# A change to a kernel

A Trainium2 kernel in Tile for eight cores. Each change is traced through the code before it is run; then its result is given, and at the end why.

## The inputs

From the reference program:

~~~python
kernel_name = 'mk_xattn_ffn_d1_seqx_r8_1ece05'
~~~

The reference program's inputs, by name, type and shape, before any split over the cores:

~~~text
x: bfloat16 [16, 256, 128]
ctx_768: bfloat16 [16, 64, 96]
L0_xattn_Wq: bfloat16 [128, 128]
L0_xattn_bq: bfloat16 [128]
L0_xattn_Wk: bfloat16 [96, 128]
L0_xattn_bk: bfloat16 [128]
L0_xattn_Wv: bfloat16 [96, 128]
L0_xattn_bv: bfloat16 [128]
L0_xattn_Wo: bfloat16 [128, 128]
L0_xattn_bo: bfloat16 [128]
L0_ffn_gate_w: bfloat16 [64, 128]
L0_ffn_gate_bias: bfloat16 [64]
L0_ffn_eg_w: bfloat16 [64, 64, 128]
L0_ffn_eu_w: bfloat16 [64, 64, 128]
L0_ffn_ed_w: bfloat16 [64, 128, 64]
L0_ffn_sg_w: bfloat16 [128, 128]
L0_ffn_su_w: bfloat16 [128, 128]
L0_ffn_sd_w: bfloat16 [128, 128]
~~~

## The kernel

This version passes the check below.

~~~python
import contextlib
import ml_dtypes
import numpy as np
import concourse.bass as bass
from concourse import mybir
from concourse.libnrt import PhysicalAddress, get_dma_mask_from_physical, logical_to_physical_core_id
BF = mybir.dt.bfloat16
F32 = mybir.dt.float32
I32 = mybir.dt.int32
ACT = mybir.ActivationFunctionType
ALU = mybir.AluOpType
AX = mybir.AxisListType
ENG = mybir.EngineType
RG = [list(range(8))]
SHARD = ("core_a", "core_b", "hbm")
SCALE = 1.0 / float(np.sqrt(8.0))
NFIX = 8
NLATE = 32 - NFIX
POOL = (0, 1, 3)
LIMIT = 60.0
SAFE = "the value is a sum of one-hot products with a table of valid offsets"
def input_shard_spec():
    return {
        "x": (SHARD, None, None),
        "ctx_768": (SHARD, None, None),
        "L0_ffn_eg_w": (SHARD, None, None),
        "L0_ffn_eu_w": (SHARD, None, None),
        "L0_ffn_ed_w": (SHARD, None, None),
    }
C_ID, C_SEL, C_ONE, C_M4, C_IO, C_TL, C_TU, C_EC, C_H, C_END = 0, 128, 384, 448, 452, 516, 580, 644, 646, 662
def _consts():
    c = np.zeros((128, C_END), np.float32)
    c[:, C_ID : C_ID + 128] = np.eye(128)
    for r in range(4):
        for hh in range(4):
            pp, s2 = divmod(hh, 2)
            o = C_SEL + pp * 128 + s2 * 64
            c[32 * r + hh, o : o + 64] = -1.0
    for p in range(128):
        s2 = p // 64
        for pp in range(2):
            o = C_ONE + pp * 32 + pp * 16 + s2 * 8
            c[p, o : o + 8] = 1.0
        c[p, C_M4 + (p % 32) // 8] = 1.0
        c[p, C_H + p // 8] = 1.0
    c[:, C_IO : C_IO + 64] = np.arange(64)[None]
    e = np.arange(64)
    c[:64, C_TL : C_TL + 64] = e[None, :] < e[:, None]
    c[:64, C_TU : C_TU + 64] = e[:, None] < e[None, :]
    c[:64, C_EC] = 128 * e
    c[:, C_EC + 1] = 1.0
    return c.astype(ml_dtypes.bfloat16)
def bc(ap, dim, n):
    shape = list(ap.shape)
    shape[dim] = n
    return ap.broadcast_to(shape)
def kernel(tc, ins, outs):
    nc = tc.nc
    out = outs[0]
    const_d = nc.inline_tensor(_consts(), name="kconst")
    x, ctx = ins["x"], ins["ctx_768"]
    with tc.sbuf_pool(name="sb", bufs=1) as sb:
        nc.scalar.preload_act_table_set("natural_log_exp_and_others")
        xs = sb.tile([128, 2, 2, 128], BF, name="xs")
        gu_raw = sb.tile([128, 8, 128], BF, name="gu_raw")
        d_raw = sb.tile([128, 8, 64], BF, name="d_raw")
        ctx_s = sb.tile([128, 96], BF, name="ctx_s")
        cst = sb.tile([128, C_END], BF, name="cst")
        wq = sb.tile([128, 128], BF, name="wq")
        wk = sb.tile([96, 128], BF, name="wk")
        wv = sb.tile([96, 128], BF, name="wv")
        wo = sb.tile([128, 128], BF, name="wo")
        bqk = sb.tile([128, 2], BF, name="bqk")
        rows = sb.tile([1, 2, 128], BF, name="rows")
        sh_raw = sb.tile([128, 3, 128], BF, name="sh_raw")
        gw_raw = sb.tile([64, 128], BF, name="gw_raw")
        gb = sb.tile([128, 64], BF, name="gb")
        gbc = sb.tile([64, 1], BF, name="gbc")
        sp = nc.sync.dma_start
        sp(out=xs[:].rearrange("p b j h -> p b (j h)"), in_=x.rearrange("b (p j) h -> p b (j h)", j=2))
        sp(out=cst[:], in_=const_d[:, :])
        sp(out=ctx_s[:], in_=ctx.rearrange("b s c -> (b s) c"))
        sp(out=wk[:], in_=ins["L0_xattn_Wk"][:, :])
        sp(out=bqk[:, 1:2], in_=ins["L0_xattn_bk"].rearrange("(p o) -> p o", o=1))
        sp(out=wq[:], in_=ins["L0_xattn_Wq"][:, :])
        sp(out=bqk[:, 0:1], in_=ins["L0_xattn_bq"].rearrange("(p o) -> p o", o=1))
        sp(out=gu_raw[0:64], in_=ins["L0_ffn_eg_w"].rearrange("e i h -> i e h"))
        sp(out=gu_raw[64:128], in_=ins["L0_ffn_eu_w"].rearrange("e i h -> i e h"))
        sp(out=d_raw[:], in_=ins["L0_ffn_ed_w"].rearrange("e h i -> h e i"))
        sp(out=wv[:], in_=ins["L0_xattn_Wv"][:, :])
        sp(out=rows[:, 0], in_=ins["L0_xattn_bv"].rearrange("(o p) -> o p", o=1))
        sp(out=rows[:, 1], in_=ins["L0_xattn_bo"].rearrange("(o p) -> o p", o=1))
        sp(out=wo[:], in_=ins["L0_xattn_Wo"][:, :])
        sp(out=gw_raw[:], in_=ins["L0_ffn_gate_w"][:, :])
        for i, n in enumerate(("sg", "su", "sd")):
            sp(out=sh_raw[:, i], in_=ins[f"L0_ffn_{n}_w"][:, :])
        nc.gpsimd.dma_start(out=gb[:], in_=bc(ins["L0_ffn_gate_bias"].rearrange("(o e) -> o e", o=1), 0, 128))
        nc.gpsimd.dma_start(out=gbc[:], in_=ins["L0_ffn_gate_bias"].rearrange("(p o) -> p o", o=1))
        ident = cst[:, C_ID : C_ID + 128]
        eps = sb.tile([128, 1], F32, name="eps")
        nc.vector.memset(eps[:], 1e-5)
        zer = sb.tile([128, 512], BF, name="zer")
        nc.vector.memset(zer[:], 0.0)
        ones1 = sb.tile([1, 128], BF, name="ones1")
        nc.vector.memset(ones1[:], 1.0)
        vbd = sb.tile([128, 2, 8, 32], BF, name="vbd")
        nc.vector.memset(vbd[:], 0.0)
        combT = sb.tile([128, 512], BF, name="combT")
        nc.vector.memset(combT[64:128], 0.0)
        ex = sb.tile([128, NFIX, 2, 64], BF, name="ex")
        nc.vector.memset(ex[64:128], 0.0)
        prm2 = sb.tile([128, 48], BF, name="prm2")
        nc.vector.memset(prm2[64:128], 0.0)
        biasp = sb.tile([128, 64], F32, name="biasp")
        my_gu = sb.tile([128, 1024], BF, name="my_gu")
        my_d = sb.tile([128, 1024], BF, name="my_d")
        all_gu = sb.tile([128, 8, 1024], BF, name="all_gu")
        all_d = sb.tile([128, 8, 1024], BF, name="all_d")
        w_gu = sb.tile([128, NFIX, 2, 2, 64], BF, name="w_gu")
        w_gul = sb.tile([128, NLATE, 2, 2, 64], BF, name="w_gul")
        w_d = sb.tile([128, NFIX, 128], BF, name="w_d")
        w_dl = sb.tile([128, NLATE, 128], BF, name="w_dl")
        shT = sb.tile([128, 448], BF, name="shT")
        x2h = sb.tile([128, 512], BF, name="x2h")
        res = sb.tile([128, 512], BF, name="res")
        got = [sb.tile([128, 512], BF, name=f"got{r}") for r in range(1, 8)]
        cnt_i = sb.tile([1, 2], I32, name="cnt_i")
        late_i = sb.tile([1, 48], I32, name="late_i")
        rank = sb.tile([64, 1], F32, name="rank")
        agu = all_gu[:].rearrange("p r f -> p (r f)")
        ad = all_d[:].rearrange("p r f -> p (r f)")
        def gather_gu(w, off, j, s2):
            return nc.gpsimd.tensor_copy(w[:, j, :, s2], agu[:, bass.ds(off, 128)].rearrange("p (g i) -> p g i", g=2))
        def gather_d(w, off, j, s2):
            ps = slice(64 * s2, 64 * s2 + 64)
            return nc.gpsimd.tensor_copy(w[ps, j], ad[ps, bass.ds(off, 128)])
        with tc.psum_pool(name="px", bufs=1) as px, tc.sbuf_pool(name="sm", bufs=1) as sm, tc.manual_schedule(engines={ENG.PE, ENG.Activation, ENG.DVE, ENG.SP, ENG.Pool}):
            def ring(shape, dt, name):
                return px.tile(shape, dt, name=name, tag="s", bufs=4)
            def one(tag, shape, dt, name):
                return px.tile(shape, dt, name=name, tag=tag, bufs=1)
            V, A, T = nc.vector, nc.scalar, nc.tensor
            x2 = px.tile([128, 4, 128], F32, name="x2")
            x2f = x2[:].rearrange("p t h -> p (t h)")
            def half(b):
                return slice(256 * b, 256 * b + 256)
            def ln_tiles(n, name):
                return [sb.tile([128, n] + sfx, F32, name=k + name) for k, sfx in (("st", [6]), ("mv", [2]), ("rs", []))]
            def rstd(rs, mv):
                A.activation(rs[:], mv[:, :, 1], ACT.Ln, bias=eps[:])
                A.activation(rs[:], rs[:], ACT.Exp, scale=-0.5)
            def warm(tag, n, cols=512):
                junk = one(tag, [128, 512], F32, "junk")
                for _ in range(n):
                    T.matmul(junk[:, 0:cols], zer[:, 0:128], zer[:, 0:cols], start=True, stop=True)
            warm("moe", 6)
            T.matmul(x2f, ident, xs[:].rearrange("p b j h -> p (b j h)"), start=True, stop=True, skip_group_check=True)
            ln1 = [ln_tiles(2, f"a{b}") for b in range(2)]
            xn = sb.tile([128, 4, 128], BF, name="xn")
            xT = sb.tile([128, 512], BF, name="xT")
            qT = sb.tile([128, 512], BF, name="qT")
            kbd = sb.tile([128, 2, 4, 64], BF, name="kbd")
            for b in range(2):
                st, mv, rs = ln1[b]
                for j in range(2):
                    V.bn_stats(st[:, j], xs[:, b, j])
                for j in range(2):
                    V.bn_aggr(mv[:, j], st[:, j])
                rstd(rs, mv)
                if b == 0:
                    cT_ps = one("r", [96, 128], BF, "cT_ps")
                    T.transpose(cT_ps[:], ctx_s[:], ident)
                    cT = sb.tile([96, 2, 2, 64], BF, name="cT")
                    V.tensor_copy(cT[:], bc(cT_ps[:].rearrange("c (b s) -> c b s", b=2).unsqueeze(2), 2, 2))
                    k_ps = one("c", [128, 2, 64], F32, "k_ps")
                    T.matmul(k_ps[:], wk[:], cT[:, :, 0], start=True, stop=True)
            for b in range(2):
                st, mv, rs = ln1[b]
                for j in range(2):
                    V.tensor_scalar(xn[:, 2 * b + j], xs[:, b, j], mv[:, j, 0:1], rs[:, j : j + 1], ALU.subtract, ALU.mult)
            warm("moe", 3)
            kT = sb.tile([128, 2, 64], BF, name="kT")
            A.activation(kT[:], k_ps[:], ACT.Identity, bias=bqk[:, 1:2])
            for b in range(2):
                xT_ps = ring([128, 256], BF, "xT_ps")
                for j in range(2):
                    T.transpose(xT_ps[:, 128 * j : 128 * j + 128], xn[:, 2 * b + j], ident)
                V.tensor_copy(xT[:, half(b)], xT_ps[:])
                warm("moe", 1, 256)
                q_ps = ring([128, 256], F32, "q_ps")
                T.matmul(q_ps[:], wq[:], xT[:, half(b)], start=True, stop=True)
                A.activation(qT[:, half(b)], q_ps[:], ACT.Identity, bias=bqk[:, 0:1])
                V.tensor_tensor(kbd[:, b], bc(kT[:, b].unsqueeze(1), 1, 4), bc(cst[:, C_M4 : C_M4 + 4].unsqueeze(2), 2, 64), ALU.mult)
            pT = sb.tile([128, 2, 4, 2, 256], BF, name="pT")
            def scores_T(b, r, m=None):
                rr = slice(32 * r, 32 * r + 32)
                e_ps = ring([128, 2, 256], F32, "e_ps")
                for pp in range(2):
                    T.matmul(e_ps[:, pp], kbd[rr, b, 2 * pp : 2 * pp + 2].rearrange("p h k -> p (h k)"), qT[rr, half(b)], start=True, stop=m is None, tile_position=(32 * r, 0))
                    if m is not None:
                        T.matmul(e_ps[:, pp], cst[rr, C_SEL + 128 * pp : C_SEL + 128 * pp + 128], m[rr, half(b)], start=False, stop=True, tile_position=(32 * r, 0))
                A.activation(pT[:, b, r], e_ps[:], ACT.Exp, scale=SCALE)
            for r in range(4):
                scores_T(0, r)
            gbf = sb.tile([64, 1], F32, name="gbf")
            r_gt = sb.tile([64, 64], F32, name="r_gt")
            r_eq = sb.tile([64, 64], F32, name="r_eq")
            prm = sb.tile([64, 64], BF, name="prm")
            ix_i = sb.tile([1, 64], I32, name="ix_i")
            rk = sb.tile([64, 1], F32, name="rk")
            qk_m = sb.tile([128, 2], F32, name="qk_m")
            qk_b = sb.tile([128, 1], BF, name="qk_b")
            bnd = sb.tile([1, 1], F32, name="bnd")
            bnd_i = sb.tile([1, 1], I32, name="bnd_i")
            tp = one("moe", [128, 8, 128], BF, "tp")
            for e in range(8):
                T.transpose(tp[:, e], gu_raw[:, e], ident)
                if e % 4 == 3:
                    scores_T(1, e // 4)
            V.tensor_reduce(qk_m[:, 1:2], kT[:].rearrange("p b s -> p (b s)"), AX.X, ALU.max, apply_absolute_value=True)
            V.tensor_reduce(qk_m[:, 0:1], qT[:], AX.X, ALU.max, apply_absolute_value=True)
            V.tensor_tensor(qk_b[:], qk_m[:, 0:1], qk_m[:, 1:2], ALU.mult)
            V.tensor_copy(my_gu[:], tp[:].rearrange("p e f -> p (e f)"))
            bd_ps = one("r", [1, 16], F32, "bd_ps")
            T.matmul(bd_ps[:], qk_b[:], cst[:, C_H : C_H + 16], start=True, stop=True)
            v_ps = one("c", [128, 2, 128], F32, "v_ps")
            for b in range(2):
                T.matmul(v_ps[:, b], cT[:, b].rearrange("c u s -> c (u s)"), wv[:], start=True, stop=False)
                T.matmul(v_ps[:, b], ones1[:], rows[:, 0], start=False, stop=True)
                scores_T(1, 2 + b)
            V.tensor_reduce(bnd[:], bd_ps[:], AX.X, ALU.max)
            V.tensor_scalar(bnd_i[:], bnd[:], LIMIT / SCALE, None, ALU.is_gt)
            for b in range(2):
                vv = v_ps[:, b].rearrange("k (r q d) -> k r q d", r=4, q=4)
                vb = vbd[:, b].rearrange("k p c -> k (p c)").rearrange("k (r z) -> k r z", r=4)
                for s2 in range(2):
                    ps = slice(64 * s2, 64 * s2 + 64)
                    for pp in range(2):
                        o = pp * 48 + s2 * 8
                        V.tensor_copy(vb[ps, :, o : o + 8], vv[ps, :, 2 * pp + s2])
            warm("moe", 2)
            _, (big,) = nc.values_load_multi_w_load_instructions(bnd_i[0:1, 0:1], min_val=0, max_val=1, skip_runtime_bounds_check_because=SAFE)
            with tc.If(big > 0):
                m_sb = sb.tile([128, 4, 4, 32], BF, name="m_sb")
                mT = sb.tile([128, 512], BF, name="mT")
                V.memset(m_sb[:], 0.0)
                for b in range(2):
                    for r in range(4):
                        rr = slice(32 * r, 32 * r + 32)
                        s_ps = ring([128, 2, 256], F32, "s_ps")
                        for j in range(2):
                            t = 2 * b + j
                            T.matmul(s_ps[:, j], qT[rr, 128 * t : 128 * t + 128], kbd[rr, b].rearrange("p h k -> p (h k)"), start=True, stop=True, tile_position=(32 * r, 0))
                        V.tensor_reduce(m_sb[:, 2 * b : 2 * b + 2, r, 0:4], s_ps[:].rearrange("p j (h k) -> p j h k", h=4), AX.X, ALU.max)
                    mT_ps = one("r", [128, 256], BF, "mT_ps")
                    for j in range(2):
                        T.transpose(mT_ps[:, 128 * j : 128 * j + 128], m_sb[:, 2 * b + j].rearrange("p r c -> p (r c)"), ident)
                    A.copy(mT[:, half(b)], mT_ps[:])
                    for r in range(4):
                        scores_T(b, r, mT)
            at = sb.tile([128, 512], BF, name="at")
            rd = sb.tile([128, 512], F32, name="rd")
            xn2 = sb.tile([128, 4, 128], BF, name="xn2")
            ln2 = [ln_tiles(2, f"b{b}") for b in range(2)]
            hold = {}
            def attend_mm(b):
                od_ps = one("c" if b == 0 else "moe", [128, 2, 256], F32, "od_ps")
                for pp in range(2):
                    for r in range(4):
                        T.matmul(od_ps[32 * r : 32 * r + 32, 1], cst[:, C_ONE + 32 * pp : C_ONE + 32 * pp + 32], pT[:, b, r, pp], start=(pp == 0), stop=(pp == 1), tile_position=(0, 32 * r))
                for pp in range(2):
                    for r in range(4):
                        T.matmul(od_ps[32 * r : 32 * r + 32, 0], vbd[:, b, 2 * r + pp], pT[:, b, r, pp], start=(pp == 0), stop=(pp == 1), tile_position=(0, 32 * r))
                A.activation(rd[:, half(b)], od_ps[:, 1], ACT.Ln)
                A.activation(rd[:, half(b)], rd[:, half(b)], ACT.Exp, scale=-1.0)
                return od_ps
            def attend(b, od_ps):
                V.tensor_tensor(at[:, half(b)], od_ps[:, 0], rd[:, half(b)], ALU.mult)
            def x2_add(b):
                for t in (2 * b, 2 * b + 1):
                    T.matmul(x2[:, t], at[:, 128 * t : 128 * t + 128], wo[:], start=False, stop=True, skip_group_check=True)
            def ln2_stats(b, rd_1=None):
                st, mv, rs = ln2[b]
                for j in range(2):
                    V.bn_stats(st[:, j], x2[:, 2 * b + j])
                for j in range(2):
                    V.bn_aggr(mv[:, j], st[:, j])
                if rd_1 is not None:
                    rd_1()
                rstd(rs, mv)
            def xn2_op(b, j):
                _, mv, rs = ln2[b]
                V.tensor_scalar(xn2[:, 2 * b + j], x2[:, 2 * b + j], mv[:, j, 0:1], rs[:, j : j + 1], ALU.subtract, ALU.mult)
            V.tensor_copy(gbf[:], gbc[:])
            V.tensor_scalar(r_gt[:], gb[0:64], gbf[:], None, ALU.is_gt)
            V.scalar_tensor_tensor(r_eq[:], gb[0:64], gbf[:], cst[0:64, C_TL : C_TL + 64], ALU.is_equal, ALU.mult)
            V.tensor_tensor(r_eq[:], r_eq[:], r_gt[:], ALU.add)
            V.tensor_reduce(rank[:], r_eq[:], AX.X, ALU.add)
            V.tensor_scalar(prm[:], cst[0:64, C_IO : C_IO + 64], rank[:], None, ALU.is_equal)
            with tc.collective(replica_groups=RG, shared_outs=[all_gu[:], all_d[:]], sems=2) as cc:
                cc.remote_dma_broadcast_einops(all_gu[:], my_gu[:], remote_sem=cc.sems[0], repeat="R p f -> S p R f")
                od = [attend_mm(0)]
                for t in range(4):
                    T.matmul(x2[:, t], ones1[:], rows[:, 1], start=False, stop=True, skip_group_check=True)
                attend(0, od[0])
                od.append(attend_mm(1))
                x2_add(0)
                tp2 = one("r", [128, 8, 128], BF, "tp2")
                for e in range(8):
                    for s2 in range(2):
                        T.transpose(tp2[64 * s2 : 64 * s2 + 64, e], d_raw[:, e], ident)
                ln2_stats(0, rd_1=lambda: attend(1, od[1]))
                V.tensor_copy(my_d[:], tp2[:].rearrange("p e f -> p (e f)"))
                x2_add(1)
                xn2_op(0, 0)
                xn2_op(0, 1)
                ln2_stats(1)
                A.preload_act_table_set("silu_and_others")
                sT_ps = one("c", [128, 448], BF, "sT_ps")
                for i in range(3):
                    T.transpose(sT_ps[:, 128 * i : 128 * i + 128], sh_raw[:, i], ident)
                T.transpose(sT_ps[:, 384:448], gw_raw[:], cst[0:64, C_ID : C_ID + 64])
                ix_ps = one("r", [1, 64], F32, "ix_ps")
                T.matmul(ix_ps[:], cst[0:64, C_EC : C_EC + 1], prm[:], start=True, stop=True)
                warm("r", 1)
                V.tensor_copy(shT[:], sT_ps[:])
                V.tensor_copy(ix_i[:], ix_ps[:])
                V.tensor_scalar(biasp[:], gb[:], 0.5, None, ALU.add)
                V.tensor_scalar(rk[:], rank[:], float(2 * NFIX), None, ALU.is_ge)
                cc.remote_dma_broadcast_einops(all_d[:], my_d[:], remote_sem=cc.sems[1], repeat="R p f -> S p R f")
                cc.wait_inc(cc.sems[0], 16, acquire=[all_gu[:]])
                cc.wait_inc(cc.sems[1], 16, acquire=[all_d[:]])
            nc.gpsimd.tensor_copy(ex[0:64], bc(prm[:, 0 : 2 * NFIX].rearrange("p (j s) -> p j s", s=2).unsqueeze(3), 3, 64))
            th = sb.tile([128, 4, 64], F32, name="th")
            sc = sb.tile([128, 4, 64], F32, name="sc")
            gm = sb.tile([128, 4, 8], F32, name="gm")
            g8 = sb.tile([128, 4, 8], F32, name="g8")
            gk = sb.tile([128, 4, 8], F32, name="gk")
            ms = sb.tile([128, 4, 64], F32, name="ms")
            t8 = sb.tile([128, 4, 8], F32, name="t8")
            ssum = sb.tile([128, 4], F32, name="ssum")
            rsum = sb.tile([128, 4], F32, name="rsum")
            sel = sb.tile([128, 4, 64], F32, name="sel")
            comb = sb.tile([128, 4, 64], BF, name="comb")
            x2T = [None, None]
            def bt(b):
                return slice(2 * b, 2 * b + 2)
            def to_h(b):
                x2T[b] = ring([128, 256], BF, "x2T_ps")
                for j in range(2):
                    T.transpose(x2T[b][:, 128 * j : 128 * j + 128], xn2[:, 2 * b + j], ident)
            def logits(b):
                V.tensor_copy(x2h[:, half(b)], x2T[b][:])
                lg = one("c" if b == 0 else "moe", [128, 2, 64], F32, "lg")
                for j in range(2):
                    t = 2 * b + j
                    T.matmul(lg[:, j], x2h[:, 128 * t : 128 * t + 128], shT[:, 384:448], start=True, stop=True)
                A.activation(th[:, bt(b)], lg[:], ACT.Tanh, scale=0.5)
            def r_sc(b):
                V.scalar_tensor_tensor(sc[:, bt(b)], th[:, bt(b)], 0.5, bc(biasp[:].unsqueeze(1), 1, 2), ALU.mult, ALU.add)
            def r_gm(b):
                V.tensor_reduce(gm[:, bt(b)], sc[:, bt(b)].rearrange("p t (g e) -> p t g e", g=8), AX.X, ALU.max)
            def r_g8(b):
                for t in (2 * b, 2 * b + 1):
                    V.max(g8[:, t], gm[:, t])
            def r_gk(b):
                V.tensor_tensor(gk[:, bt(b)], gm[:, bt(b)], bc(g8[:, bt(b), 3:4], 2, 8), ALU.is_ge)
            def r_ms(b):
                V.tensor_tensor(ms[:, bt(b)].rearrange("p t (g e) -> p (t g) e", g=8), sc[:, bt(b)].rearrange("p t (g e) -> p (t g) e", g=8), bc(gk[:, bt(b)].rearrange("p t g -> p (t g)").unsqueeze(2), 2, 8), ALU.mult)
            def r_t8(b):
                for t in (2 * b, 2 * b + 1):
                    V.max(t8[:, t], ms[:, t])
            def r_sum(b):
                V.tensor_reduce(ssum[:, bt(b)], t8[:, bt(b), 0:6], AX.X, ALU.add)
            def r_sel(b):
                for t in (2 * b, 2 * b + 1):
                    V.scalar_tensor_tensor(sel[:, t], ms[:, t], t8[:, t, 5:6], ms[:, t], ALU.is_ge, ALU.mult)
            def r_eps(b):
                V.tensor_scalar(ssum[:, bt(b)], ssum[:, bt(b)], 1e-8, None, ALU.add)
            def r_rec(b):
                V.reciprocal(rsum[:, bt(b)], ssum[:, bt(b)])
            def r_comb(b):
                for t in (2 * b, 2 * b + 1):
                    V.tensor_scalar(comb[:, t], sel[:, t], rsum[:, t : t + 1], None, ALU.mult)
            def r_combT(b):
                cbT_ps = one("r", [64, 256], BF, "cbT_ps")
                for j in range(2):
                    T.transpose(cbT_ps[:, 128 * j : 128 * j + 128], comb[:, 2 * b + j], ident)
                V.tensor_copy(combT[0:64, half(b)], cbT_ps[:])
            s_sb = [sm.tile([128, 512], BF, name=f"s_sb{i}") for i in range(NFIX + 2)]
            u_sb = [sm.tile([128, 512], BF, name=f"u_sb{i}") for i in range(NFIX + 1)]
            su_sb = [sm.tile([128, 512], BF, name=f"su_sb{i}") for i in range(NFIX)]
            c_sb = [sm.tile([128, 512], BF, name=f"c_sb{i}") for i in range(2)]
            sc_sb = [sm.tile([128, 512], BF, name=f"sc_sb{i}") for i in range(2)]
            h_sb = sm.tile([128, 2, 512], BF, name="h_sb")
            h_sh = sm.tile([128, 512], BF, name="h_sh")
            g_t, u_t, c_t = {}, {}, {}
            def wgu(w, j, g):
                return w[:, j, g].rearrange("p s i -> p (s i)")
            def s_of(j):
                return s_sb[NFIX if j < 0 else j][:]
            def gu_mm(j, t, g):
                t[j] = ring([128, 512], F32, "gu_ps")
                T.matmul(t[j][:], shT[:, 128 * g : 128 * g + 128] if j < 0 else wgu(w_gu, j, g), x2h[:], start=True, stop=True)
            def g_mm(j):
                gu_mm(j, g_t, 0)
            def u_mm(j):
                gu_mm(j, u_t, 1)
            def silu(j):
                A.activation(s_of(j), g_t[j][:], ACT.Silu)
            def pre(j):
                g_mm(j)
                u_mm(j)
                silu(j)
                A.copy(u_sb[j if j >= 0 else NFIX][:], u_t[j][:])
                if j < 0:
                    nc.gpsimd.tensor_tensor(h_sh[:], u_sb[NFIX][:], s_of(j), ALU.mult)
                elif j in POOL:
                    nc.gpsimd.tensor_tensor(su_sb[j][:], u_sb[j][:], s_of(j), ALU.mult)
            def cmb(j):
                c_t[j] = one("moe" if j % 2 else "c", [128, 512], F32, "c_ps")
                T.matmul(c_t[j][:], ex[:, j].rearrange("p s f -> p (s f)"), combT[:], start=True, stop=True)
            def hid(j):
                if j not in POOL:
                    V.tensor_tensor(su_sb[j][:], u_sb[j][:], s_of(j), ALU.mult)
                V.tensor_tensor(h_sb[:, j % 2], c_t[j][:], su_sb[j][:], ALU.mult)
            def down(j):
                for t in range(4):
                    h = (h_sh[:] if j < 0 else h_sb[:, j % 2])[:, 128 * t : 128 * t + 128]
                    T.matmul(x2[:, t], h, shT[:, 256:384] if j < 0 else w_d[:, j], start=False, stop=True, skip_group_check=True)
            _, offs_po = nc.values_load_multi_w_load_instructions(ix_i[0:1, 0 : 2 * NFIX], engines=[ENG.Pool], min_val=0, max_val=63 * 128, skip_runtime_bounds_check_because=SAFE)
            for s in range(2 * NFIX):
                gather_gu(w_gu, offs_po[s], s // 2, s % 2)
            to_h(0)
            logits(0)
            xn2_op(1, 0)
            xn2_op(1, 1)
            to_h(1)
            r_sc(0)
            logits(1)
            r_gm(0)
            pre(-1)
            for s in range(NFIX):
                gather_d(w_d, offs_po[s], s // 2, s % 2)
            r_g8(0)
            r_sc(1)
            r_gk(0)
            r_gm(1)
            r_ms(0)
            r_g8(1)
            pre(0)
            r_t8(0)
            r_gk(1)
            r_sum(0)
            r_ms(1)
            r_sel(0)
            r_eps(0)
            r_t8(1)
            r_rec(0)
            pre(1)
            for s in range(NFIX, 2 * NFIX):
                gather_d(w_d, offs_po[s], s // 2, s % 2)
            r_sum(1)
            r_comb(0)
            r_sel(1)
            r_eps(1)
            r_rec(1)
            r_combT(0)
            r_comb(1)
            pre(2)
            r_combT(1)
            lt = one("r", [64, 64], F32, "lt")
            act_f = sb.tile([64, 1], F32, name="act_f")
            act_b = sb.tile([64, 1], BF, name="act_b")
            pos = sb.tile([64, 1], F32, name="pos")
            for t in range(4):
                T.matmul(lt[:, 0:1], comb[:, t], cst[:, C_EC + 1 : C_EC + 2], start=(t == 0), stop=(t == 3))
            cmb(0)
            cmb(1)
            V.scalar_tensor_tensor(act_f[:], lt[:, 0:1], 0.0, rk[:], ALU.is_gt, ALU.mult)
            V.tensor_copy(act_b[:], act_f[:])
            hid(0)
            pre(3)
            lp = one("r", [64, 64], F32, "lp")
            T.matmul(lp[:, 0:1], cst[0:64, C_TU : C_TU + 64], act_b[:], start=True, stop=True)
            V.tensor_copy(pos[:], lp[:, 0:1])
            V.tensor_scalar(prm2[0:64], cst[0:64, C_IO : C_IO + 48], pos[:], act_f[:], ALU.is_equal, ALU.mult)
            for j in range(1, NFIX):
                if j + 1 < NFIX:
                    cmb(j + 1)
                if j + 3 < NFIX:
                    pre(j + 3)
                if j == 1:
                    li = one("r", [1, 64], F32, "li")
                    T.matmul(li[:, 0:48], cst[0:64, C_EC : C_EC + 1], prm2[0:64], start=True, stop=True)
                    T.matmul(li[:, 48:49], act_b[:], cst[0:64, C_EC + 1 : C_EC + 2], start=True, stop=True)
                    down(-1)
                hid(j)
                if j == 1:
                    V.tensor_scalar(cnt_i[:, 0:1], li[:, 48:49], 1.0, None, ALU.max)
                    V.tensor_copy(late_i[:], li[:, 0:48])
                down(j - 1)
            gp, up, cp = [None] * 2, [None] * 2, [None] * 2
            for i in range(2):
                gp[i], up[i] = ring([128, 512], F32, "g_l"), ring([128, 512], F32, "u_l")
                cp[i] = one("moe" if i else "c", [128, 512], F32, "c_l")
            sl = s_sb[NFIX:]
            s_w, s_pe, s_a, s_v, s_x2, s_done = (tc.alloc_semaphore(n) for n in ("s_w", "s_pe", "s_a", "s_v", "s_x2", "s_done"))
            fin = [t[:] for t in (w_dl, w_gul, w_d, x2h, combT, all_gu, all_d, prm2, x2, res, h_sb, cnt_i, late_i, *gp, *up, *cp, *sl, *c_sb, *sc_sb)]
            with tc.tile_critical(name="late", done={(s_done, 1): fin}):
                _, (n,) = nc.values_load_multi_w_load_instructions(cnt_i[0:1, 0:1], min_val=1, max_val=48, skip_runtime_bounds_check_because=SAFE)
                regs = {}
                def late_pair(k):
                    b = k % 2
                    if k % 8 == 0:
                        _, v = nc.values_load_multi_w_load_instructions(late_i[0:1, 2 * k : 2 * k + 16], engines=[ENG.Pool], min_val=0, max_val=63 * 128, skip_runtime_bounds_check_because=SAFE)
                        regs.update({2 * k + i: v[i] for i in range(16)})
                    gather_gu(w_gul, regs[2 * k], k, 0)
                    gather_gu(w_gul, regs[2 * k + 1], k, 1).then_inc(s_w, 1)
                    gather_d(w_dl, regs[2 * k], k, 0).then_inc(s_w, 1)
                    nc.gpsimd.wait_ge(s_w, 3 * k + 2)
                    gather_d(w_dl, regs[2 * k + 1], k, 1).then_inc(s_w, 1)
                    nc.gpsimd.wait_ge(s_w, 3 * k + 3)
                    nc.tensor.wait_ge(s_w, 3 * k + 1)
                    if k >= 2:
                        nc.tensor.wait_ge(s_a, 2 * k - 2)
                    nc.tensor.matmul(gp[b][:], wgu(w_gul, k, 0), x2h[:], start=True, stop=True).then_inc(s_pe, 1)
                    for s2 in range(2):
                        m = nc.tensor.matmul(cp[b][64 * s2 : 64 * s2 + 64], bc(prm2[:, 2 * k + s2 : 2 * k + s2 + 1], 1, 64), combT[:], start=True, stop=True, tile_position=(0, 64 * s2))
                    m.then_inc(s_pe, 1)
                    if k >= 2:
                        nc.tensor.wait_ge(s_v, 2 * k - 2)
                    nc.tensor.matmul(up[b][:], wgu(w_gul, k, 1), x2h[:], start=True, stop=True).then_inc(s_pe, 1)
                    if k:
                        nc.tensor.wait_ge(s_w, 3 * k)
                        nc.tensor.wait_ge(s_v, 2 * k)
                        for t in range(4):
                            nc.tensor.matmul(x2[:, t], h_sb[:, 1 - b, 128 * t : 128 * t + 128], w_dl[:, k - 1], start=False, stop=True, skip_group_check=True)
                    else:
                        down(NFIX - 1)
                    nc.scalar.wait_ge(s_pe, 3 * k + 1)
                    if k >= 2:
                        nc.scalar.wait_ge(s_v, 2 * k - 3)
                    nc.scalar.activation(sl[b][:], gp[b][:], ACT.Silu).then_inc(s_a, 1)
                    nc.scalar.wait_ge(s_pe, 3 * k + 2)
                    nc.scalar.copy(c_sb[b][:], cp[b][:]).then_inc(s_a, 1)
                    nc.vector.wait_ge(s_a, 2 * k + 2)
                    nc.vector.tensor_tensor(sc_sb[b][:], sl[b][:], c_sb[b][:], ALU.mult).then_inc(s_v, 1)
                    nc.vector.wait_ge(s_v, 2 * k + 1)
                    nc.vector.wait_ge(s_pe, 3 * k + 3)
                    nc.vector.tensor_tensor(h_sb[:, b], up[b][:], sc_sb[b][:], ALU.mult).then_inc(s_v, 1)
                def last_down(k):
                    nc.tensor.wait_ge(s_w, 3 * k + 3)
                    nc.tensor.wait_ge(s_v, 2 * k + 2)
                    for t in range(4):
                        m = nc.tensor.matmul(x2[:, t], h_sb[:, k % 2, 128 * t : 128 * t + 128], w_dl[:, k], start=False, stop=True, skip_group_check=True)
                    m.then_inc(s_x2, 1)
                    nc.vector.wait_ge(s_x2, 1)
                    nc.vector.tensor_copy(res[:], x2f).then_inc(s_done, 1)
                def late(k):
                    late_pair(k)
                    if k + 1 == NLATE:
                        return last_down(k)
                    with nc.If(n <= 2 * (k + 1)):
                        last_down(k)
                    with nc.Else():
                        late(k + 1)
                    for eng in (nc.gpsimd, nc.tensor, nc.scalar, nc.vector, nc.sync):
                        eng.nop(nofuse=True)
                late(0)
            with tc.collective(replica_groups=RG, shared_outs=[t[:] for t in got], sems=7) as cc:
                for arm in tc.SwitchCoreId([ENG.Pool, ENG.SP, ENG.Activation]):
                    rank0 = arm.logical - arm.logical % 8
                    r = arm.logical - rank0
                    def mask(a, b):
                        return get_dma_mask_from_physical(*(logical_to_physical_core_id(rank0 + k, arm.node_id_4) for k in (a, b)))
                    if r:
                        pa = PhysicalAddress.from_phys(logical_to_physical_core_id(rank0, arm.node_id_4), node_id=arm.node_id_4)
                        cc.remote_dma(got[r - 1][:], res[:], remote_sem=cc.sems[r - 1], pid=pa.pnc, routing_id=pa.rid, dma_engine_mask=mask(r, 0))
                    else:
                        cc.wait_entry_barrier(synchronizes=[got[0][:]])
                        for k, eng in zip((0, 1, 4, 5, 2, 3, 6, 7), (nc.sync, nc.sync, nc.scalar, nc.scalar, nc.sync, nc.scalar, nc.sync, nc.scalar)):
                            if k:
                                cc.wait_inc(cc.sems[k - 1], mask(k, 0).bit_count(), acquire=[got[k - 1][:]])
                            eng.dma_start(
                                out=out[2 * k : 2 * k + 2].rearrange("b (p j) h -> p b (j h)", j=2),
                                in_=(got[k - 1] if k else res)[:].rearrange("p (b f) -> p b f", b=2))
~~~

## The check

Each version is built for the chip and then run in the instruction-level simulator with its race detector on. The run must end, and the outputs must be finite and agree with the reference within bounds. A version can fail by a data race, a semaphore race, a deadlock, NaN or inf, wrong values, a read of memory that it has not written, or a refusal by the build. The simulator fills memory that was never written with NaN and refuses most reads of bytes that still belong to an earlier tile. Tile gives a tile its slot at its first write; tiles of one tag take their slots in the order in which the code first writes them, while other ready work may be reordered; a deadlock over slots is found when the kernel is built.

## Change 1, to the kernel above

~~~diff
--- before.py
+++ after.py
@@ -212,24 +212,27 @@
             qk_b = sb.tile([128, 1], BF, name="qk_b")
             bnd = sb.tile([1, 1], F32, name="bnd")
             bnd_i = sb.tile([1, 1], I32, name="bnd_i")
-            tp = one("moe", [128, 8, 128], BF, "tp")
-            for e in range(8):
-                T.transpose(tp[:, e], gu_raw[:, e], ident)
-                if e % 4 == 3:
-                    scores_T(1, e // 4)
-            V.tensor_reduce(qk_m[:, 1:2], kT[:].rearrange("p b s -> p (b s)"), AX.X, ALU.max, apply_absolute_value=True)
-            V.tensor_reduce(qk_m[:, 0:1], qT[:], AX.X, ALU.max, apply_absolute_value=True)
-            V.tensor_tensor(qk_b[:], qk_m[:, 0:1], qk_m[:, 1:2], ALU.mult)
-            V.tensor_copy(my_gu[:], tp[:].rearrange("p e f -> p (e f)"))
-            bd_ps = one("r", [1, 16], F32, "bd_ps")
-            T.matmul(bd_ps[:], qk_b[:], cst[:, C_H : C_H + 16], start=True, stop=True)
             v_ps = one("c", [128, 2, 128], F32, "v_ps")
             for b in range(2):
                 T.matmul(v_ps[:, b], cT[:, b].rearrange("c u s -> c (u s)"), wv[:], start=True, stop=False)
                 T.matmul(v_ps[:, b], ones1[:], rows[:, 0], start=False, stop=True)
-                scores_T(1, 2 + b)
-            V.tensor_reduce(bnd[:], bd_ps[:], AX.X, ALU.max)
-            V.tensor_scalar(bnd_i[:], bnd[:], LIMIT / SCALE, None, ALU.is_gt)
+            tp = one("moe", [128, 8, 128], BF, "tp")
+            for e in range(4):
+                T.transpose(tp[:, e], gu_raw[:, e], ident)
+            scores_T(1, 0)
+            for e in range(4, 8):
+                T.transpose(tp[:, e], gu_raw[:, e], ident)
+            bd_ps = one("r", [1, 16], F32, "bd_ps")
+            T.matmul(bd_ps[:], qk_b[:], cst[:, C_H : C_H + 16], start=True, stop=True)
+            for r in range(1, 4):
+                scores_T(1, r)
+            sT_ps = one("r", [128, 448], BF, "sT_ps")
+            for i in range(3):
+                T.transpose(sT_ps[:, 128 * i : 128 * i + 128], sh_raw[:, i], ident)
+            T.transpose(sT_ps[:, 384:448], gw_raw[:], cst[0:64, C_ID : C_ID + 64])
+            V.tensor_reduce(qk_m[:, 1:2], kT[:].rearrange("p b s -> p (b s)"), AX.X, ALU.max, apply_absolute_value=True)
+            V.tensor_reduce(qk_m[:, 0:1], qT[:], AX.X, ALU.max, apply_absolute_value=True)
+            V.tensor_tensor(qk_b[:], qk_m[:, 0:1], qk_m[:, 1:2], ALU.mult)
             for b in range(2):
                 vv = v_ps[:, b].rearrange("k (r q d) -> k r q d", r=4, q=4)
                 vb = vbd[:, b].rearrange("k p c -> k (p c)").rearrange("k (r z) -> k r z", r=4)
@@ -238,7 +241,9 @@
                     for pp in range(2):
                         o = pp * 48 + s2 * 8
                         V.tensor_copy(vb[ps, :, o : o + 8], vv[ps, :, 2 * pp + s2])
-            warm("moe", 2)
+            V.tensor_reduce(bnd[:], bd_ps[:], AX.X, ALU.max)
+            V.tensor_scalar(bnd_i[:], bnd[:], LIMIT / SCALE, None, ALU.is_gt)
+            V.tensor_copy(my_gu[:], tp[:].rearrange("p e f -> p (e f)"))
             _, (big,) = nc.values_load_multi_w_load_instructions(bnd_i[0:1, 0:1], min_val=0, max_val=1, skip_runtime_bounds_check_because=SAFE)
             with tc.If(big > 0):
                 m_sb = sb.tile([128, 4, 4, 32], BF, name="m_sb")
@@ -303,6 +308,7 @@
                 for t in range(4):
                     T.matmul(x2[:, t], ones1[:], rows[:, 1], start=False, stop=True, skip_group_check=True)
                 attend(0, od[0])
+                A.copy(shT[:], sT_ps[:])
                 od.append(attend_mm(1))
                 x2_add(0)
                 tp2 = one("r", [128, 8, 128], BF, "tp2")
@@ -310,20 +316,15 @@
                     for s2 in range(2):
                         T.transpose(tp2[64 * s2 : 64 * s2 + 64, e], d_raw[:, e], ident)
                 ln2_stats(0, rd_1=lambda: attend(1, od[1]))
-                V.tensor_copy(my_d[:], tp2[:].rearrange("p e f -> p (e f)"))
+                A.copy(my_d[:], tp2[:].rearrange("p e f -> p (e f)"))
+                ix_ps = one("c", [1, 64], F32, "ix_ps")
+                T.matmul(ix_ps[:], cst[0:64, C_EC : C_EC + 1], prm[:], start=True, stop=True)
                 x2_add(1)
                 xn2_op(0, 0)
                 xn2_op(0, 1)
                 ln2_stats(1)
                 A.preload_act_table_set("silu_and_others")
-                sT_ps = one("c", [128, 448], BF, "sT_ps")
-                for i in range(3):
-                    T.transpose(sT_ps[:, 128 * i : 128 * i + 128], sh_raw[:, i], ident)
-                T.transpose(sT_ps[:, 384:448], gw_raw[:], cst[0:64, C_ID : C_ID + 64])
-                ix_ps = one("r", [1, 64], F32, "ix_ps")
-                T.matmul(ix_ps[:], cst[0:64, C_EC : C_EC + 1], prm[:], start=True, stop=True)
-                warm("r", 1)
-                V.tensor_copy(shT[:], sT_ps[:])
+                warm("moe", 3)
                 V.tensor_copy(ix_i[:], ix_ps[:])
                 V.tensor_scalar(biasp[:], gb[:], 0.5, None, ALU.add)
                 V.tensor_scalar(rk[:], rank[:], float(2 * NFIX), None, ALU.is_ge)
~~~

### Trace

1. Hunks in order.
 - Hunk 1a: the `v_ps` matmuls (tag "c") move ahead of `tp` (tag "moe"). The `gu_raw` transposes and `scores_T(1, ...)` are re-cut.
 - Hunk 1b: `bd_ps` (tag "r") and its matmul on `qk_b` move ahead of the three DVE lines that make `qk_m` and `qk_b`.
 - Hunk 1c: `sT_ps` moves from tag "c" inside the collective to tag "r" before the `If`, with its four transposes.
 - Hunk 2: `warm("moe", 2)` goes. The `bnd`, `bnd_i` and `my_gu` lines now follow the `vbd` copies.
 - Hunk 3: `A.copy(shT[:], sT_ps[:])` is added after `attend(0, od[0])`.
 - Hunk 4: the `my_d` copy moves to ScalarE, `ix_ps` moves from tag "r" to "c", `warm("r", 1)` becomes `warm("moe", 3)`, and the DVE `shT` copy is removed.

2. PSUM inventory. `x2` is 4*128*4 = 2048 B, one bank. Tag "s" has 4 slots; "moe", "c" and "r" have one each. That is 1+4+3 = 8 banks, all of PSUM. `sT_ps` is 448*2 = 896 B, so it fits one bank, and no tag is added. Space does not change.

3. Hunk 1a, tag "c": `k_ps` is last read by `A.activation(kT[:], k_ps[:], ...)`, earlier in the code, so `v_ps` can take the slot. `v_ps` is read by the `vbd` copies, which precede `od_ps` of `attend_mm(0)`. The inputs `cT`, `wv`, `ones1` and `rows` all have earlier writers. This move closes.

4. Hunk 1a, tag "moe": the `junk` tiles of `warm` have no reader, then `tp` is filled by 4+4 transposes. `bd_ps` and `sT_ps` lie in another bank. `tp` is read by `V.tensor_copy(my_gu[:], ...)` before the `If`, and the next "moe" tile is `od_ps` of batch 1. No holder of this slot waits on a later "moe" tile.

5. Hunk 1b: who writes `qk_b` before `T.matmul(bd_ps[:], qk_b[:], ...)`? Every earlier line naming it is only the allocation `qk_b = sb.tile([128, 1], BF, ...)`. Its single writer, `V.tensor_tensor(qk_b[:], qk_m[:, 0:1], qk_m[:, 1:2], ALU.mult)`, now comes after the matmul, `scores_T(1, 1..3)` and `sT_ps`. Dependencies are taken from the history of accesses, so the matmul gets no read-after-write edge; the writer instead gets a write-after-read edge to the matmul. The read is of a tile that has no contents. `bnd` and `big` would then come from unwritten bytes. This is a fault on every schedule. How it shows at build is not printed; in the simulator it would show as an unwritten read.

6. Hunk 1b/1c, tag "r" before the `If`: first writes run `cT_ps`, `bd_ps`, `sT_ps`. `sT_ps` needs `bd_ps` released, whose last reader is `V.tensor_reduce(bnd[:], bd_ps[:], ...)`. Do PE and DVE wait on each other? On DVE the lines before it are the `qk_m`/`qk_b` ops and eight `vbd` copies, needing `kT`, `qT`, `v_ps` and the completed `bd_ps` matmul. None needs `sT_ps`. So PE waits for DVE and DVE finishes; this part has no cycle.

7. Tag "r" across the `If`: when does `sT_ps` give its slot back? Its only reader is `A.copy(shT[:], sT_ps[:])`, in hunk 3, inside the collective, well after `with tc.If(big > 0):`. A slot is released only after all accessors, so "r" is occupied throughout the `If`.

8. Does the body of the `If` need "r"? Yes: `mT_ps = one("r", [128, 256], BF, "mT_ps")`, once for b=0 and again for b=1. The first `T.transpose(mT_ps[:, ...], ...)` is its first write, so it must obtain the single "r" slot there. That slot belongs to `sT_ps` until the ScalarE copy.

9. Can the ScalarE copy run first? ScalarE has its own lines in the body: `A.copy(mT[:, half(b)], mT_ps[:])` and the `Exp` in `scores_T(b, r, mT)`. The body is one unit, with nothing outside interleaved in it. `tc.manual_schedule(engines={... ENG.Activation ...})` names ScalarE among the engines kept in written order. On ScalarE the order is body, `attend_mm(0)` Ln/Exp, then `A.copy(shT...)`. So `mT_ps` waits for `sT_ps`'s release, that release waits for the `shT` copy, and the copy stands behind a body that needs `mT_ps`. It is a cycle.

10. Does it matter that `big` is 0 at run time? Slots are assigned while building, for the body as written, whether or not the branch is taken. In the version before, "r" went `bd_ps` → `mT_ps` → `tp2`, and `bnd` was reduced before the `If`, so the slot was free on entry; `sT_ps` was a "c" tile written long after the branch. The change alone puts a live "r" tile across the branch.

11. Hunk 3 apart from the slot: ScalarE reading bf16 from PSUM and writing SBUF is legal, and `shT` is read later by `logits` and `pre`. `tp2` (tag "r") is first written after `A.copy(shT...)` in code, so without the branch the slot order would work.

12. Hunk 4, `my_d` on ScalarE: `tp2` is bf16 PSUM, a legal read for ScalarE, and copy is a filler function in every table set according to the Trainium skill's ScalarE page. The broadcast of `my_d` comes later in code and takes its dependency from that write.

13. Hunk 4, `ix_ps` on "c": `od_ps` of batch 0 is last read by `attend(0, od[0])`, earlier in code. `ix_ps` is read by `V.tensor_copy(ix_i[:], ix_ps[:])`, before `lg` of batch 0 takes "c". `prm` is written by DVE before the collective. It closes.

14. Hunk 4, `warm("moe", 3)`: "moe" holds `od_ps` of batch 1, last read by `attend(1, od[1])` run through `rd_1` in `ln2_stats(0, ...)`. That is earlier in the code and does not wait for the new junk. `lg` of batch 1 follows. It closes.

15. Weighing. Two faults are certain in the text: `qk_b` is read ahead of its only writer, and "r" is held by `sT_ps` over an `If` whose `mT_ps` needs it. The unwritten bytes would be noticed by the simulator, unless the builder already objects to such a read, which no printed line shows. The slot cycle is met while the kernel is being built, before any simulation. The forecast is a deadlock over the "r" slot found at build, with the unwritten read of `qk_b` as the next most likely first report.

Verdict before the run: it deadlocks (chance of passing: 3 in 100).

### Result

The version deadlocked.

~~~text
concourse.bass_interp.DeadlockException: Deadlock detected!
Tile mT_ps_349 (needed by I-329, BassTileConditionalBlock from kernel.py::248) is waiting for a slot of tag 'r' of pool 'px' (bufs=1); all of that tag's slots are held by sT_ps_303.
If the tiles on a line above must be live at the same time, raise bufs= for their tag or give some of them another tag.
Core 0, ins I-430, InstTensorCopy from kernel.py::299 deadlocked waiting for instruction I-329, BassTileConditionalBlock from kernel.py::248 to start in instruction I-430
Core 0, ins I-431, InstTensorScalarPtr from kernel.py::300 deadlocked waiting for instruction I-430, InstTensorCopy from kernel.py::299 to complete in instruction I-431
Core 0, ins I-432, InstTensorScalarPtr from kernel.py::301 deadlocked waiting for instruction I-430, InstTensorCopy from kernel.py::299 to complete in instruction I-432
Core 0, ins I-432, InstTensorScalarPtr from kernel.py::301 deadlocked waiting for instruction I-431, InstTensorScalarPtr from kernel.py::300 to start in instruction I-432
Core 0, ins I-433, InstTensorTensor from kernel.py::302 deadlocked waiting for instruction I-431, InstTensorScalarPtr from kernel.py::300 to complete in instruction I-433
Core 0, ins I-433, InstTensorTensor from kernel.py::302 deadlocked waiting for instruction I-432, InstTensorScalarPtr from kernel.py::301 to complete in instruction I-433
Core 0, ins I-434, InstTensorReduce from kernel.py::303 deadlocked waiting for instruction I-433, InstTensorTensor from kernel.py::302 to complete in instruction I-434
Core 0, ins I-435, InstTensorScalarPtr from kernel.py::304 deadlocked waiting for instruction I-434, InstTensorReduce from kernel.py::303 to complete in instruction I-435
Core 0, ins I-437, InstRemoteDMABroadcastHostgenTriggerAnt from kernel.py::305 deadlocked waiting for instruction I-329, BassTileConditionalBlock from kernel.py::248 to start in instruction I-437
Core 0, ins I-438, InstRegisterAlu from /op
~~~

## Trying a fix

Steps 7 to 9 found it: mT_ps_349, needed by block I-329, waits for tag 'r', held by sT_ps_303. A repair must put the ScalarE `shT` copy before the `If`. Step 5's unwritten `qk_b` needs its three DVE lines before the `bd_ps` matmul.

~~~diff
--- before.py
+++ after.py
@@ -223,4 +223,7 @@
             for e in range(4, 8):
                 T.transpose(tp[:, e], gu_raw[:, e], ident)
+            V.tensor_reduce(qk_m[:, 1:2], kT[:].rearrange("p b s -> p (b s)"), AX.X, ALU.max, apply_absolute_value=True)
+            V.tensor_reduce(qk_m[:, 0:1], qT[:], AX.X, ALU.max, apply_absolute_value=True)
+            V.tensor_tensor(qk_b[:], qk_m[:, 0:1], qk_m[:, 1:2], ALU.mult)
             bd_ps = one("r", [1, 16], F32, "bd_ps")
             T.matmul(bd_ps[:], qk_b[:], cst[:, C_H : C_H + 16], start=True, stop=True)
@@ -231,7 +234,5 @@
                 T.transpose(sT_ps[:, 128 * i : 128 * i + 128], sh_raw[:, i], ident)
             T.transpose(sT_ps[:, 384:448], gw_raw[:], cst[0:64, C_ID : C_ID + 64])
-            V.tensor_reduce(qk_m[:, 1:2], kT[:].rearrange("p b s -> p (b s)"), AX.X, ALU.max, apply_absolute_value=True)
-            V.tensor_reduce(qk_m[:, 0:1], qT[:], AX.X, ALU.max, apply_absolute_value=True)
-            V.tensor_tensor(qk_b[:], qk_m[:, 0:1], qk_m[:, 1:2], ALU.mult)
+            A.copy(shT[:], sT_ps[:])
             for b in range(2):
                 vv = v_ps[:, b].rearrange("k (r q d) -> k r q d", r=4, q=4)
@@ -309,5 +310,4 @@
                     T.matmul(x2[:, t], ones1[:], rows[:, 1], start=False, stop=True, skip_group_check=True)
                 attend(0, od[0])
-                A.copy(shT[:], sT_ps[:])
                 od.append(attend_mm(1))
                 x2_add(0)
~~~

Tag "r" now runs `bd_ps`, `sT_ps`, `mT_ps`, `tp2`, with `sT_ps` released before the branch. The new ScalarE wait leads through `sT_ps` to the `bnd` reduction, whose DVE predecessors need only `v_ps`, `kT` and `qT`, so no cycle forms. `qk_b` is written before its read. No space is added. The remaining risk is a fault in the moved `ix_ps`, `my_d` or `warm` lines that the deadlock hid; their slot orders close. Chance of passing: 90 in 100.

The patched version passed the check.

The run confirms that the patched version builds and ends with right values; it was not run on a chip. The patch cures the fault and keeps the early transposes, but gives up the `shT` copy's place inside the collective. "A repair must put the ScalarE `shT` copy before the `If`" is too strong: another tag for `mT_ps` would also break the cycle. The `qk_b` move was not tested alone.

## Why change 1 failed

The rule that decides is that a tile keeps its slot until its last accessor is done, and a conditional block takes slots for its whole body as one unit. The message shows it: the block I-329 waits to start for the slot of `mT_ps`, which `sT_ps` holds. The only reader of `sT_ps` is written behind the block on ScalarE, whose written order is kept, so neither can go first. Before the change, `bd_ps` was reduced ahead of the `If`, and `sT_ps` was a "c" tile first written behind it. The `qk_b` read falls under a separate rule: a read takes its order from a writer earlier in the code.

On a chip. The build stops while the instructions are being ordered, so no program exists and nothing reaches a chip.

The trace in hindsight. The forecast was right, and steps 7 to 9 decided it. Recounted: 896 B for `sT_ps`, 1+4+3 = 8 banks, and eight `vbd` copies all hold. Step 5's second fault, the read of `qk_b` before its only writer, is plain in the code, but no run shows it alone; in the patched version its writer comes first. Step 15's doubt about which report comes first is settled: the slot deadlock. The printed message is cut before any line that names the `shT` copy; that this copy is the blocked release follows from the code. The pass of the patched version agrees with the order in step 6: the wait of `sT_ps` for the `bnd` reduction closes no cycle, even with ScalarE now waiting for it ahead of the block.

To carry over. When a tile is moved to before a conditional block while its last reader stays after it, look inside the block for tiles of the same tag, and count whether the tag has a slot left for them, even if the branch is never taken at run time.
